# Causal-convolution state-space block with gated norm and gated feed-forward

A Trainium2 kernel in raw Bass, and a series of changes to it. Each change is traced through the code, then its result is given.

The kernel runs in three stages, `prologue`, `heads` and `ffn`, and every engine has its own instruction stream ordered against the others only by semaphores. In `heads` each engine loops over J (G = 8 passes) with two units q per pass, and the wait values are linear in J. The sync engine streams JW = 32 weight tiles per pass through four `w_raw` slots; the scalar engine's `split_hi` and the vector engine's `split_lo` turn each into a high and a low part for `project` or `out_rows`. A unit convolves four channel tiles and then scans eight chunks, with `m_t`, `xdt`, `bcg` and `state` double-buffered by c % 2. PSUM banks 4 to 7 serve first as `U` and then as `GATE`, `EB` and `YD`.

## The inputs

The reference program's inputs, by name, type and shape:

~~~text
L0_attn_hidden_states: float32 [1, 1024, 512]
L0_attn_in_proj_w: float32 [18560, 512]
L0_attn_conv_w: float32 [10240, 1, 4]
L0_attn_conv_b: float32 [10240]
L0_attn_dt_bias: float32 [128]
L0_attn_A_log: float32 [128]
L0_attn_D: float32 [128]
L0_attn_norm_weight: float32 [8192]
L0_attn_out_proj_w: float32 [512, 8192]
L0_ffn_W_gate: float32 [1376, 512]
L0_ffn_W_up: float32 [1376, 512]
L0_ffn_W_down: float32 [512, 1376]
~~~

## The kernel

This version passes the check below. Parts that the changes do not touch are left out, as marked.

~~~python
from contextlib import ExitStack
import concourse.bass as bass
from concourse import mybir
F32 = mybir.dt.float32
F32R = mybir.dt.float32r
BF16 = mybir.dt.bfloat16
ALU = mybir.AluOpType
ACT = mybir.ActivationFunctionType
P = 128
L = 1024
NC = L // P
HID = 512
KC = HID // P
HEADS = 128
HD = 64
G = 8
TAPS = 4
UP = 4
UT = 2 * UP
JT = 2 * UT + G
JW = 2 * UT + 2 * G
BANK = 512
EPS = 1e-5
DFF = 1376
FT = -(-DFF // P)
KR = 24
KS = KR + 12
def wait(eng, sem, value):
    if isinstance(value, int) and value <= 0:
        return
    eng.wait_ge(sem, value)
def project(pe, out, w_hi, w_lo, x_hi, x_lo, cols):
    for kc in range(KC):
        w = slice(kc * P, (kc + 1) * P)
        pe.matmul(out, w_hi[:, w], x_hi[:, kc, cols], start=(kc == 0), stop=False)
        pe.matmul(out, w_hi[:, w], x_lo[:, kc, cols], start=False, stop=False)
        last = pe.matmul(out, w_lo[:, w], x_hi[:, kc, cols], start=False, stop=(kc == KC - 1))
    return last
def out_rows(pe, out, x_hi, x_lo, w_hi, w_lo, rows, first, final):
    pe.matmul(out, x_hi[:, rows], w_hi[:, :], start=first, stop=False)
    pe.matmul(out, x_hi[:, rows], w_lo[:, :], start=False, stop=False)
    return pe.matmul(out, x_lo[:, rows], w_hi[:, :], start=False, stop=final)
def build(nc, x, w_bcdt, w_main, w_ffn, w_down, bc_par, conv_par, norm_w, dt_bias, a_log,
          ident_c, tri_c, after_c, ones_c, rows_c, out):
    ctx = ExitStack()
    with ctx:
        def sb(name, shape, dt, stack=ctx):
            return stack.enter_context(nc.sbuf_tensor(name, shape, dt))
        bcg_dram = nc.dram_tensor("bcg_scratch", (NC, P, G, 3, P), F32, kind="Internal").ap()
        acs_dram = nc.dram_tensor("acs_scratch", (G, G, 3, 2, L), BF16, kind="Internal").ap()
        psum = ctx.enter_context(nc.psum_tensor("psum", [P, 8 * BANK], F32))
        def banks(b, n=1):
            return psum[:, b * BANK:(b + n) * BANK]
# ... lines 54 to 73 left out
def layer_norm_stats(dve, src, stats, mv, sem, base):
    for t in range(NC):
        last = dve.bn_stats(stats[:, t, :], src[:, t, :])
    last.then_inc(sem, 1)
    dve.wait_ge(sem, base + 1)
    for t in range(NC):
        last = dve.bn_aggr(mv[:, t, :], stats[:, t, :])
    last.then_inc(sem, 1)
def prologue(nc, a):
# ... lines 83 to 89 left out
    with ctx:
        def sb(name, shape, dt):
            return ctx.enter_context(nc.sbuf_tensor(name, shape, dt))
        def sem(name):
            return ctx.enter_context(nc.semaphore("p_" + name))
# ... lines 95 to 125 left out
        U = [banks(4, 2), banks(6, 2)]
        TR, GP = banks(0, 2), banks(2, 2)
        with nc.Block() as block:
            @block.sync
            def _(sp):
# ... lines 131 to 140 left out
                for k in range(2):
                    sp.dma_start(cpar[k][:, :], a["bc_par"][k]).then_inc(s_cpar[k], 16)
                sp.wait_ge(s_lo, 1)
                sp.dma_start(w_raw[0][:, :], w_bcdt[2]).then_inc(s_raw[0], 16)
                sp.wait_ge(s_keep, 3)
# ... lines 146 to 151 left out
                def store_bg(g):
                    sp.wait_ge(s_tev, g + 1)
                    sp.dma_start(bcg_dram[:, :, g, 0, :].rearrange("c p n -> p c n"), b_st[:, :, :])\
                      .then_inc(s_stb, 16)
                    sp.wait_ge(s_gmv, g + 1)
                    sp.dma_start(bcg_dram[:, :, g, 2, :].rearrange("c p n -> p c n"), g_st[:, :, :])\
                      .then_inc(s_stg, 16)
                def group(g, more, before):
                    if more:
                        sp.wait_ge(s_lo, 2 * g + 2)
                        sp.dma_start(w_raw[1][:, :], w_bcdt[2 * g + 3]).then_inc(s_raw[1], 16)
                        sp.wait_ge(s_lo, 2 * g + 3)
                        sp.dma_start(w_raw[0][:, :], w_bcdt[2 * g + 4]).then_inc(s_raw[0], 16)
                    if before:
# ... lines 166 to 181 left out
            def split_hi(act, n, slot, raw_count):
                wait(act, s_raw[slot], 16 * raw_count)
                wait(act, s_mm, n - 1)
                act.activation(w_hi[slot][:, :], w_raw[slot][:, :], ACT.Copy).then_inc(s_hi, 1)
            def split_lo(dve, n, slot):
                dve.wait_ge(s_hi, n + 1)
                dve.tensor_tensor(w_lo[slot][:, :], w_raw[slot][:, :], w_hi[slot][:, :].bitcast(F32),
                                  ALU.subtract).then_inc(s_lo, 1)
            @block.scalar
            def _(act):
# ... lines 192 to 216 left out
                def group(g, more, before):
                    split_hi(act, 2 * g + 2, 0, g + 2)
                    for k in range(2):
# ... lines 220 to 228 left out
                        if not k and before:
                            act.wait_ge(s_tr, g)
                            wait(act, s_stb, 16 * (g - 1))
                            act.activation(b_st[:, :, :], TR.rearrange("p (c n) -> p c n", n=P), ACT.Copy)\
                               .then_inc(s_tev, 1)
# ... lines 234 to 246 left out
            def _(dve):
# ... lines 248 to 254 left out
                for t in range(NC):
                    dve.tensor_scalar(xn[:, t, :], x_sb[:, t, :], mv[:, t, 0:1], rstd[:, t:t + 1],
                                      ALU.subtract, ALU.mult).then_inc(s_xn, 1)
                for t in range(NC):
                    dve.wait_ge(s_xh, t + 1)
# ... lines 260 to 268 left out
                def step(ins):
                    soft[0] += 1
                    ins.then_inc(s_soft, 1)
                    dve.wait_ge(s_soft, soft[0])
# ... lines 273 to 285 left out
                dve.scalar_tensor_tensor(adt[:, :, :], dt_s[:, :, :], -1.0,
                                         alog_b[:, :].unsqueeze(1).to_broadcast([P, NC, HEADS]),
                                         ALU.mult, ALU.mult).then_inc(s_adt, 1)
                dve.wait_ge(s_dec, 2)
                dve.tensor_tensor(dtdec[:, :, :], dt_s[:, :, :], m0[:, :, :], ALU.mult)
# ... lines 291 to 296 left out
                def group(g, more, before):
                    split_lo(dve, 2 * g + 2, 0)
                    for k in range(2):
                        m = 2 * g + k
                        if k and before:
                            mask_products(g - 1)
                        taps(m, k)
                        if not k and more:
                            split_lo(dve, 2 * g + 3, 1)
                def taps(m, k):
                    dve.wait_ge(s_tap, m + 1)
                    for s in range(1, TAPS):
                        dve.scalar_tensor_tensor(hb[k][:, s:], U[k][:, :L - s], cpar[k][:, TAPS - 1 - s:TAPS - s],
                                                 hb[k][:, s:], ALU.mult, ALU.add).then_inc(s_taps[s - 1], 1)
                        if s < TAPS - 1:
                            dve.wait_ge(s_taps[s - 1], m + 1)
                def mask_products(g):
                    dve.wait_ge(s_gm, g + 1)
                    wait(dve, s_stg, 16 * g)
                    dve.tensor_tensor(g_st[:, :, :], GP.rearrange("p (c n) -> p c n", n=P),
                                      tri[:, :].unsqueeze(1).to_broadcast([P, NC, P]), ALU.mult)\
                       .then_inc(s_gmv, 1)
# ... lines 319 to 324 left out
            def _(pe):
                pe.wait_ge(s_const, 16)
                for t in range(NC):
# ... lines 328 to 331 left out
                    last.then_inc(s_xt, 1)
                pe.wait_ge(s_lo, 1)
                pe.wait_ge(s_xl, NC)
                for t in range(NC):
# ... lines 336 to 357 left out
                def proj(g, k):
                    n = 2 * g + k + 1
                    pe.wait_ge(s_lo, n + 1)
                    wait(pe, s_cv, 2 * g + k - 1)
                    for h in range(2):
                        last = project(pe, U[k][:, h * BANK:(h + 1) * BANK], w_hi[n0(k)], w_lo[n0(k)],
                                       xT_hi, xT_lo, slice(h * BANK, (h + 1) * BANK))
                    last.then_inc(s_mm, 1)
                def n0(k):
                    return 1 - k
                def products(g):
                    pe.wait_ge(s_silu, 2 * g + 1)
                    wait(pe, s_tev, g)
                    for c in range(NC):
                        last = pe.transpose(TR[:, c * P:(c + 1) * P], hb[0][:, c * P:(c + 1) * P], ident[:, :])
                    last.then_inc(s_tr, 1)
                    pe.wait_ge(s_silu, 2 * g + 2)
                    wait(pe, s_gmv, g)
                    for c in range(NC):
                        cs = slice(c * P, (c + 1) * P)
                        last = pe.matmul(GP[:, cs], hb[0][:, cs], hb[1][:, cs], start=True, stop=True)
                    last.then_inc(s_gm, 1)
# ... lines 380 to 386 left out
def heads(nc, a):
# ... lines 388 to 393 left out
    with ctx:
        def sb(name, shape, dt):
            return ctx.enter_context(nc.sbuf_tensor(name, shape, dt))
        def sem(name):
            return ctx.enter_context(nc.semaphore("h_" + name))
        UC = UP * P
# ... lines 400 to 432 left out
        U = [banks(4, 2), banks(6, 2)]
        TR = banks(0, 2)
        D, GATE, EB, YD, YO, ST = banks(2, 2), [banks(4), banks(5)], banks(6), banks(7), banks(0), banks(1)
        def tok(c):
            return slice(c * P, (c + 1) * P)
        def by_head(t, c, J, q):
            v = t[:, c, bass.ds(16 * J, 16)].rearrange("s (r q i) -> s q i r", r=2, q=2)[:, q]
            return v.unsqueeze(3).to_broadcast([P, UP, 2, HD])
        def pairs(t):
            return t.rearrange("p (i r d) -> p i r d", i=UP, r=2)
        def done8(J, q, c):
            return 16 * J + 8 * q + c
        def done7(J, q, c):
            return 14 * J + 7 * q + c
        def done6(J, q, c):
            return 12 * J + 6 * q + c
        def summed(J, q, i):
            return 7 * J + 4 * q + i
        with nc.Block() as block:
            @block.sync
            def _(sp):
                sp.dma_start(rows_f[:, :], rows_c).then_inc(s_rows, 16)
                def load_w(J, n, src):
                    sp.wait_ge(s_lo, JW * J + max(n - 3, 0))
                    sp.dma_start(w_raw[n % 4][:, :], w_main[J, src]).then_inc(s_raw[n % 4], 16)
                def source(n):
                    return n if n < 2 * UT else 2 * UT + (n - 2 * UT) % G
                def load_bcg(J, q, c):
                    sp.wait_ge(s_yd, done8(J, q, c) - 1 if c >= 2 else done8(J, q, 0))
                    sp.dma_start(bcg[c % 2][:, :, :, :], bcg_dram[c, :, UP * q:UP * q + UP, :, :])\
                      .then_inc(s_bcg[c % 2], 16)
                def unit(J, q):
                    first = UT * q
                    if q == 0:
                        for n in range(UP):
                            load_w(J, n, source(n))
                    for n in range(first + UP, first + UT):
                        load_w(J, n, source(n))
                    sp.wait_ge(s_pat, 3)
                    sp.wait_ge(s_yd, done8(J, q, 0))
                    for i in range(UP):
                        sp.dma_start(sums_mv[i:KR:UP, i, :],
                                     acs_dram[J, UP * q + i].rearrange("a r l -> (a r) l"))\
                          .then_inc(s_sums, 16)
                    for p3 in range(3):
                        lo = KR + UP * p3
                        sp.dma_start(sums_st[lo:lo + UP, :, :], acs_dram[J, UP * q:UP * q + UP, p3, :, :])\
                          .then_inc(s_sums, 16)
                    load_bcg(J, q, 0)
                    load_bcg(J, q, 1)
                    for c in range(NC):
                        if c == 0 and q:
                            sp.wait_ge(s_lo, JW * J + 1)
                            sp.dma_start(nwt[:, :], a["norm_w"][J]).then_inc(s_nwt, 16)
                        if c % 2 == 0:
                            load_w(J, first + UT + c // 2, source(first + UT + c // 2))
                        if c + 2 < NC:
                            load_bcg(J, q, c + 2)
                with sp.Fori(0, G) as J:
                    sp.wait_ge(s_skip, 8 * J)
                    sp.dma_start(cpar[:, :, :], a["conv_par"][J]).then_inc(s_cpar, 16)
                    unit(J, 0)
                    unit(J, 1)
                    for n in range(2 * UT + UP, JW):
                        load_w(J, n, source(n))
            def split_hi(act, J, n):
                s = n % 2
                act.wait_ge(s_raw[n % 4], 16 * (JW // 4) * J + 16 * (n // 4 + 1))
                wait(act, s_mm, JW * J + n - 1 if n else JW * J)
                if n < 2 * UT:
                    ins = act.activation(w_hi[s][:, :], w_raw[n % 4][:, :], ACT.Copy)
                else:
                    ins = act.activation(w_hi[s][:, :], w_raw[n % 4][:, :], ACT.Copy,
                                         scale=nwt[:, (n - 2 * UT) % G:(n - 2 * UT) % G + 1])
                ins.then_inc(s_hi, 1)
            def split_lo(dve, J, n):
                s = n % 2
                dve.wait_ge(s_hi, JW * J + n + 1)
                if n < 2 * UT:
                    ins = dve.tensor_tensor(w_lo[s][:, :], w_raw[n % 4][:, :], w_hi[s][:, :].bitcast(F32),
                                            ALU.subtract)
                else:
                    ins = dve.scalar_tensor_tensor(w_lo[s][:, :], w_raw[n % 4][:, :],
                                                   nwt[:, (n - 2 * UT) % G:(n - 2 * UT) % G + 1],
                                                   w_hi[s][:, :].bitcast(F32), ALU.mult, ALU.subtract)
                ins.then_inc(s_lo, 1)
            @block.scalar
            def _(act):
                def evacuate(J, q, i):
                    act.wait_ge(s_tr, 8 * J + 4 * q + i + 1)
                    if i == 0:
                        act.wait_ge(s_xg, 8 * J + 4 * q)
                    act.activation(hst[:, :, i * P:(i + 1) * P], TR.rearrange("p (c n) -> p c n", n=P), ACT.Copy)\
                       .then_inc(s_tev, 1)
                def exp_sums(J, q, c):
                    act.wait_ge(s_d, done8(J, q, c) + 1)
                    wait(act, s_yd, done8(J, q, c) - 1 if c >= 2 else done8(J, q, 0))
                    act.activation(D, D, ACT.Abs).then_inc(s_dabs, 1)
                    act.wait_ge(s_dabs, done8(J, q, c) + 1)
                    act.activation(m_t[c % 2][:, :, :], D.rearrange("p (r n) -> p r n", r=2), ACT.Exp,
                                   scale=-1.0).then_inc(s_dexp, 1)
                    if c:
                        act.wait_ge(s_e, done7(J, q, c))
                        act.wait_ge(s_t1, done7(J, q, max(c - 2, 0)))
                        act.activation(edec[c % 2][:, :], EB, ACT.Exp).then_inc(s_eexp, 1)
                def unit(J, q):
                    first = UT * q
                    split_hi(act, J, first)
                    if q == 0:
                        act.wait_ge(s_cpar, 16 * J + 16)
                    for i in range(UP):
                        m = 8 * J + 4 * q + i
                        split_hi(act, J, first + i + 1)
                        act.wait_ge(s_mm, JW * J + first + i + 1)
                        if i < 2:
                            act.wait_ge(s_sa, 7 * J + 3 * q)
                        else:
                            act.wait_ge(s_tr, m - 1)
                        act.activation(hb[i % 2][:, :], U[i % 2], ACT.Identity,
                                       bias=cpar[:, 4 * q + i, TAPS:TAPS + 1],
                                       scale=cpar[:, 4 * q + i, TAPS - 1:TAPS]).then_inc(s_tap, 1)
                        if i:
                            evacuate(J, q, i - 1)
                        act.wait_ge(s_cv, m + 1)
                        act.activation(hb[i % 2][:, :], hb[i % 2][:, :], ACT.Silu).then_inc(s_silu, 1)
                        act.wait_ge(s_silu, m + 1)
                        if q == 0 and i == 0:
                            act.wait_ge(s_glo, 16 * J)
                        act.activation(hsc[:, 4 * q + i, :], hb[i % 2][:, :], ACT.Copy,
                                       scale=cpar[:, 4 * q + i, TAPS + 1:TAPS + 2]).then_inc(s_skip, 1)
                    evacuate(J, q, UP - 1)
                    exp_sums(J, q, 0)
                    for c in range(NC):
                        n = first + UP + c // 2
                        if c + 1 < NC:
                            exp_sums(J, q, c + 1)
                        if c % 2 == 0 and c // 2 < UP - 1:
                            split_hi(act, J, n + 1)
                        if c % 2 == 0:
                            act.wait_ge(s_g, 8 * J + 4 * q + c // 2 + 1)
                        else:
                            act.wait_ge(s_mm, JW * J + n + 1)
                        act.wait_ge(s_xdt, done8(J, q, c) + 1)
                        act.wait_ge(s_xdec, done7(J, q, min(c + 1, NC - 1)))
                        act.activation(hst[:, c, :], GATE[c % 2], ACT.Copy).then_inc(s_gev, 1)
                    def square(i):
                        act.wait_ge(s_xg, 8 * J + 4 * q + i + 1)
                        if q == 0 and i == 0:
                            act.wait_ge(s_rp, J)
                        elif i >= 2:
                            act.wait_ge(s_sa, summed(J, q, i - 2))
                        dst = sq_acc if q == 0 and i == 0 else hb[i % 2]
                        act.activation(dst[:, :], hsc[:, 4 * q + i, :], ACT.Square).then_inc(s_sq, 1)
                    act.wait_ge(s_gev, done8(J, q, NC))
                    for i in range(UP):
                        g = hst[:, 2 * i:2 * i + 2, :]
                        act.activation(g, g, ACT.Silu).then_inc(s_gs, 1)
                        if i:
                            square(i - 1)
                    square(UP - 1)
                with act.Fori(0, G) as J:
                    unit(J, 0)
                    unit(J, 1)
                    act.wait_ge(s_nwt, 16 * J + 16)
                    split_hi(act, J, 2 * UT)
                    for k in range(2 * G):
                        half, i = divmod(k, G)
                        if k + 1 < 2 * G:
                            split_hi(act, J, 2 * UT + k + 1)
                        wait(act, s_mm, JW * J + 2 * UT + max(k - 1, 0))
                        act.activation(g_hi[k % 2][:, :], hsc[:, i, half * BANK:(half + 1) * BANK], ACT.Copy)\
                           .then_inc(s_ghi, 1)
                        if k == 3:
                            act.wait_ge(s_rv, J + 1)
                            act.activation(rs[:, :], rs[:, :], ACT.Sqrt).then_inc(s_rq, 1)
            @block.vector
            def _(dve):
                dve.wait_ge(s_rows, 16)
                dve.tensor_copy(sums_mv[:, :, :], rows_f[:, 0:4].unsqueeze(2).to_broadcast([KS, UP, L]))\
                   .then_inc(s_pat, 1)
                dve.tensor_copy(sums_st[:, :, :], rows_f[:, 4:6].unsqueeze(2).to_broadcast([KS, 2, L]))\
                   .then_inc(s_pat, 1)
                dve.tensor_copy(half_st[:, :].rearrange("k (r d) -> k r d", r=2),
                                rows_f[:, 6:8].unsqueeze(2).to_broadcast([KS, 2, HD])).then_inc(s_pat, 1)
                def scale_dt(J, q, c):
                    if c == 0:
                        dve.wait_ge(s_tev, 8 * J + 4 * q + UP)
                    dve.wait_ge(s_yd, done8(J, q, max(c - 1, 0)))
                    dve.tensor_tensor(pairs(xdt[c % 2][:, :]), pairs(hst[:, c, :]), by_head(dt_s, c, J, q),
                                      ALU.mult).then_inc(s_xdt, 1)
                def decay_products(J, q, c):
                    dve.wait_ge(s_dexp, done8(J, q, c) + 1)
                    dve.wait_ge(s_bcg[c % 2], 16 * (8 * J + 4 * q + c // 2 + 1))
                    v = m_t[c % 2][:, :, :].rearrange("p r (i l) -> p r i l", i=UP)
                    dve.tensor_tensor(v, v, bcg[c % 2][:, :, 2, :].unsqueeze(1).to_broadcast([P, 2, UP, P]),
                                      ALU.mult).then_inc(s_m, 1)
                def unit(J, q):
                    first = UT * q
                    split_lo(dve, J, first)
                    for i in range(UP):
                        m = 8 * J + 4 * q + i
                        split_lo(dve, J, first + i + 1)
                        dve.wait_ge(s_tap, m + 1)
                        for s in range(1, TAPS):
                            dve.scalar_tensor_tensor(hb[i % 2][:, s:], U[i % 2][:, :L - s],
                                                     cpar[:, 4 * q + i, TAPS - 1 - s:TAPS - s],
                                                     hb[i % 2][:, s:], ALU.mult, ALU.add)\
                               .then_inc(s_taps[s - 1], 1)
                            if s < TAPS - 1:
                                dve.wait_ge(s_taps[s - 1], m + 1)
                    scale_dt(J, q, 0)
                    decay_products(J, q, 0)
                    dve.wait_ge(s_skip, 8 * J + 4 * q + UP)
                    for c in range(NC):
                        y = hsc[:, 4 * q:4 * q + UP, tok(c)]
                        n = first + UP + c // 2
                        if c + 1 < NC:
                            scale_dt(J, q, c + 1)
                        if c:
                            dve.wait_ge(s_yo, done7(J, q, c))
                            dve.wait_ge(s_eexp, done7(J, q, c))
                            wait(dve, s_y2, done7(J, q, c - 1))
                            dve.tensor_tensor(y_off[:, :], YO, edec[c % 2][:, :], ALU.mult).then_inc(s_t1, 1)
                        if c < NC - 1:
                            dve.wait_ge(s_s, done7(J, q, c + 1))
                            if c:
                                dve.wait_ge(s_carry, done6(J, q, c))
                                ins = dve.tensor_tensor(state[(c + 1) % 2][:, :], carried[:, :], ST, ALU.add)
                            else:
                                ins = dve.tensor_copy(state[1][:, :], ST)
                            ins.then_inc(s_state, 1)
                        dve.wait_ge(s_yd, done8(J, q, c) + 1)
                        dve.tensor_tensor(y, y, YD.rearrange("p (i l) -> p i l", i=UP), ALU.add)\
                           .then_inc(s_y1, 1)
                        if c % 2 == 0 and c // 2 < UP - 1:
                            split_lo(dve, J, n + 1)
                        if c + 1 < NC:
                            decay_products(J, q, c + 1)
                        if c:
                            dve.wait_ge(s_y1, done8(J, q, c) + 1)
                            dve.wait_ge(s_t1, done7(J, q, c))
                            dve.tensor_tensor(y, y, y_off[:, :].rearrange("p (i l) -> p i l", i=UP), ALU.add)\
                               .then_inc(s_y2, 1)
                    dve.wait_ge(s_y1, done8(J, q, NC))
                    dve.wait_ge(s_y2, done7(J, q, NC - 1))
                    for i in range(UP):
                        dve.wait_ge(s_gs, 8 * J + 4 * q + i + 1)
                        y = hsc[:, 4 * q + i, :]
                        dve.tensor_tensor(y, y, hst[:, 2 * i:2 * i + 2, :].rearrange("p c n -> p (c n)"),
                                          ALU.mult).then_inc(s_xg, 1)
                def add_rows(J, half):
                    dve.wait_ge(s_mm, JW * J + 2 * UT + G * (half + 1))
                    for t in range(4):
                        row = 4 * half + t
                        last = dve.scalar_tensor_tensor(acc[:, row, :], banks(4 - 4 * half + t), rs[:, row:row + 1],
                                                        acc[:, row, :], ALU.mult, ALU.add)
                    last.then_inc(s_acc, 1)
                with dve.Fori(0, G) as J:
# ... lines 691 to 693 left out
                    for k in range(2 * G):
# ... lines 695 to 700 left out
                        if k == 2:
                            dve.wait_ge(s_rp, J + 1)
                            dve.tensor_scalar(rs[:, :], banks(0)[:, 0:NC], 1.0 / (G * P), EPS,
                                              ALU.mult, ALU.add).then_inc(s_rv, 1)
                        if k == 6:
                            dve.wait_ge(s_rq, J + 1)
# ... lines 707 to 713 left out
            def _(pool):
                def scale_decay(J, q, c):
                    if c == 0:
                        pool.wait_ge(s_tev, 8 * J + 4 * q + UP)
                    pool.wait_ge(s_s, done7(J, q, max(c - 1, 0)))
                    pool.tensor_tensor(pairs(xdec[c % 2][:, :]), pairs(hst[:, c, :]), by_head(dtdec, c, J, q),
                                       ALU.mult).then_inc(s_xdec, 1)
                def unit(J, q):
                    scale_decay(J, q, 0)
                    for c in range(NC - 1):
                        if c + 1 < NC - 1:
                            scale_decay(J, q, c + 1)
                        if c:
                            pool.wait_ge(s_state, done7(J, q, c))
                            pool.tensor_tensor(pairs(carried[:, :]), pairs(state[c % 2][:, :]),
                                               by_head(ealast, c, J, q), ALU.mult).then_inc(s_carry, 1)
                    for i in range(0 if q else 1, UP):
                        pool.wait_ge(s_sq, 8 * J + 4 * q + i + 1)
                        pool.wait_ge(s_sa, summed(J, q, i - 1))
                        pool.tensor_tensor(sq_acc[:, :], sq_acc[:, :], hb[i % 2][:, :], ALU.add)\
                            .then_inc(s_sa, 1)
# ... lines 735 to 738 left out
            def _(pe):
                def transposes(J, q, i):
# ... lines 741 to 744 left out
                    elif i == 0:
                        pe.wait_ge(s_t1, done7(J, q, 0))
                        pe.wait_ge(s_state, done7(J, q, 0))
                    else:
                        pe.wait_ge(s_tev, m)
# ... lines 750 to 752 left out
                def sum_decays(J, q, c):
                    pe.wait_ge(s_dexp, done8(J, q, c))
                    for r in range(2):
                        last = pe.matmul(banks(2 + r), sums_st[:, r, tok(c)], sums_mv[:, :, tok(c)],
                                         start=True, stop=True)
                    last.then_inc(s_d, 1)
                def sum_starts(J, q, c):
                    pe.wait_ge(s_eexp, done7(J, q, c - 1))
                    pe.matmul(EB, half_st[:, :], sums_mv[:, :, tok(c)], start=True, stop=True).then_inc(s_e, 1)
                def unit(J, q):
                    first = UT * q
                    for i in range(UP):
                        n = first + i
                        if i >= 2:
                            pe.wait_ge(s_cv, 8 * J + 4 * q + i - 1)
                        elif q == 0 and i == 0:
                            pe.wait_ge(s_acc, 2 * J)
                        elif i == 0:
                            pe.wait_ge(s_gev, done8(J, q, 0))
                            pe.wait_ge(s_y1, done8(J, q, 0))
                            pe.wait_ge(s_eexp, done7(J, q, 0))
                        pe.wait_ge(s_lo, JW * J + n + 1)
                        for h in range(2):
                            last = project(pe, U[i % 2][:, h * BANK:(h + 1) * BANK], w_hi[n % 2], w_lo[n % 2],
                                           xT_hi, xT_lo, slice(h * BANK, (h + 1) * BANK))
                        last.then_inc(s_mm, 1)
                        if i:
                            transposes(J, q, i - 1)
                    pe.wait_ge(s_sums, 16 * 7 * (2 * J + q + 1))
                    pe.wait_ge(s_pat, 3)
                    sum_decays(J, q, 0)
                    transposes(J, q, UP - 1)
                    for c in range(NC):
                        n = first + UP + c // 2
                        b, s = bcg[c % 2], c % 2
                        pe.wait_ge(s_bcg[s], 16 * (8 * J + 4 * q + c // 2 + 1))
                        if c:
                            pe.wait_ge(s_state, done7(J, q, c))
                            pe.wait_ge(s_t1, done7(J, q, c - 1))
                            for i in range(UP):
                                last = pe.matmul(YO[:, tok(i)], state[s][:, tok(i)], b[:, i, 1, :],
                                                 start=True, stop=True)
                            last.then_inc(s_yo, 1)
                        else:
                            pe.wait_ge(s_tev, 8 * J + 4 * q + UP)
                        if c < NC - 1:
                            pe.wait_ge(s_xdec, done7(J, q, c + 1))
                            for i in range(UP):
                                last = pe.matmul(ST[:, tok(i)], b[:, i, 0, :], xdec[s][:, tok(i)],
                                                 start=True, stop=True)
                            last.then_inc(s_s, 1)
                        pe.wait_ge(s_m, done8(J, q, c) + 1)
                        pe.wait_ge(s_xdt, done8(J, q, c) + 1)
                        if c:
                            pe.wait_ge(s_y1, done8(J, q, c))
                        for i in range(UP):
                            for r in range(2):
                                x0 = i * P + r * HD
                                last = pe.matmul(YD[r * HD:(r + 1) * HD, tok(i)], xdt[s][:, x0:x0 + HD],
                                                 m_t[s][:, r, tok(i)], start=True, stop=True)
                        last.then_inc(s_yd, 1)
                        if c + 1 < NC:
                            pe.wait_ge(s_dexp, done8(J, q, c) + 1)
                            sum_decays(J, q, c + 1)
                            sum_starts(J, q, c + 1)
                        if c >= 2:
                            pe.wait_ge(s_gev, done8(J, q, c) - 1)
                        pe.wait_ge(s_lo, JW * J + n + 1)
                        last = project(pe, GATE[s], w_hi[n % 2], w_lo[n % 2], xT_hi, xT_lo,
                                       slice(s * BANK, (s + 1) * BANK))
                        last.then_inc(s_mm if s else s_g, 1)
                with pe.Fori(0, G) as J:
                    unit(J, 0)
                    unit(J, 1)
                    pe.wait_ge(s_gev, done8(J, 1, NC))
                    pe.wait_ge(s_y1, done8(J, 1, NC))
                    pe.wait_ge(s_eexp, done7(J, 1, NC - 1))
                    for k in range(2 * G):
                        half, i = divmod(k, G)
                        if k == G:
                            pe.wait_ge(s_rv, J + 1)
                        pe.wait_ge(s_glo, 16 * J + k + 1)
                        pe.wait_ge(s_lo, JW * J + 2 * UT + k + 1)
                        for t in range(4):
                            last = out_rows(pe, banks(4 - 4 * half + t), g_hi[k % 2], g_lo[k % 2],
                                            w_hi[k % 2], w_lo[k % 2], tok(t), i == 0, i == G - 1)
                        last.then_inc(s_mm, 1)
                        if k == 1:
                            pe.wait_ge(s_sa, summed(J, 1, UP - 1))
                            pe.wait_ge(s_t1, done7(J, 1, NC - 1))
                            pe.wait_ge(s_state, done7(J, 1, NC - 1))
                            for t in range(NC):
                                last = pe.matmul(banks(0)[:, t:t + 1], sq_acc[:, tok(t)], ones[:, 0:1],
                                                 start=True, stop=True)
                            last.then_inc(s_rp, 1)
def ffn(nc, a):
# ... lines 849 to 853 left out
    with ctx:
        def sb(name, shape, dt):
            return ctx.enter_context(nc.sbuf_tensor(name, shape, dt))
        def sem(name):
            return ctx.enter_context(nc.semaphore("f_" + name))
# ... lines 859 to 867 left out
        NT = 2 * FT
        NW = NT + 2 * FT
        with nc.Block() as block:
            @block.sync
            def _(sp):
                for t in range(NC):
                    sp.dma_start(x_sb[:, t, :], x[t * P:(t + 1) * P, :]).then_inc(s_x, 16)
                for n in range(NW):
                    wait(sp, s_lo, n - 3)
                    src = w_ffn[n] if n < NT else w_down[(n - NT) % FT]
                    sp.dma_start(w_raw[n % 4][:, :], src).then_inc(s_raw[n % 4], 16)
                for half in range(2):
                    sp.wait_ge(s_out, half + 1)
                    for t in range(4 * half, 4 * half + 4):
                        sp.dma_start(out[t * P:(t + 1) * P, :], x_sb[:, t, :]).then_inc(s_x, 16)
                sp.wait_ge(s_x, 16 * 2 * NC)
            @block.scalar
            def _(act):
                def split_hi(n):
                    if n >= NW:
                        return
                    act.wait_ge(s_raw[n % 4], 16 * (n // 4 + 1))
                    wait(act, s_mm, n - 1)
                    act.activation(w_hi[n % 2][:, :], w_raw[n % 4][:, :], ACT.Copy).then_inc(s_hi, 1)
                for k in range(2):
# ... lines 893 to 900 left out
                for f in range(FT):
                    act.wait_ge(s_mm, 2 * f + 1)
                    wait(act, s_h, f - 1)
                    act.activation(hb[f % 2][:, :], banks(4 * (f % 2), 2), ACT.Silu).then_inc(s_silu, 1)
                    split_hi(2 * f + 2)
                    split_hi(2 * f + 3)
                for k in range(2 * FT):
                    half, f = divmod(k, FT)
                    wait(act, s_mm, NT + k - 1 if k >= 2 else 0)
                    act.wait_ge(s_h, f + 1)
                    act.activation(g_hi[k % 2][:, :], h_ff[:, f, half * BANK:(half + 1) * BANK], ACT.Copy)\
# ... lines 912 to 919 left out
            def _(dve):
                links = [0]
                def step(ins):
                    links[0] += 1
                    ins.then_inc(s_ln, 1)
                    dve.wait_ge(s_ln, links[0])
                def split_lo(n):
                    if n >= NW:
                        return
                    dve.wait_ge(s_hi, n + 1)
                    dve.tensor_tensor(w_lo[n % 2][:, :], w_raw[n % 4][:, :], w_hi[n % 2][:, :].bitcast(F32),
                                      ALU.subtract).then_inc(s_lo, 1)
                def normalise(t, dst, src):
                    return dve.tensor_scalar(dst, src, mv[:, t, 0:1], rstd[:, t:t + 1], ALU.subtract, ALU.mult)
# ... lines 934 to 995 left out
            def _(pe):
# ... lines 997 to 1003 left out
                for f in range(FT):
                    for k in range(2):
                        n = 2 * f + k
                        pe.wait_ge(s_lo, n + 1)
                        wait(pe, s_h, f - 1)
                        for h in range(2):
                            last = project(pe, banks(4 * (f % 2) + 2 * k + h), w_hi[n % 2], w_lo[n % 2],
# ... lines 1011 to 1013 left out
                for k in range(2 * FT):
                    half, f = divmod(k, FT)
                    pe.wait_ge(s_glo, k + 1)
                    pe.wait_ge(s_lo, NT + k + 1)
                    for t in range(4):
                        last = out_rows(pe, banks(4 - 4 * half + t), g_hi[k % 2], g_lo[k % 2], w_hi[k % 2],
                                        w_lo[k % 2], slice(t * P, (t + 1) * P), f == 0, f == FT - 1)
                    last.then_inc(s_mm, 1)
def kernel(**inputs):
# ... lines 1023 to 1028 left out
    def pairs_first(v):
        v = v.reshape((G, 2, 2, UP, HD) + v.shape[1:])
        v = v.transpose((0, 2, 3, 1, 4) + tuple(range(5, v.ndim)))
        return v.reshape((G, 2, UP, P) + v.shape[5:])
    def tiles(w):
        n = w.shape[0]
        return np.ascontiguousarray(w.reshape(n, P, KC, P).transpose(0, 3, 2, 1).reshape(n, P, KC * P))
# ... lines 1036 to 1042 left out
    def channels(v):
        b = v[inter:].reshape(2, G, P, -1).swapaxes(0, 1).reshape(2 * G, P, -1)
        return b, pairs_first(v[:inter]).reshape(G, 2 * UP, P, -1).swapaxes(1, 2)
# ... lines 1046 to 1075 left out
    aps = [nc.dram_tensor(n, v.shape, F32, kind="ExternalInput").ap() for n, v in arrays.items()]
    out = nc.dram_tensor("out", (L, hid), F32, kind="ExternalOutput").ap()
# ... lines 1078 to 1081 left out
~~~

## The check

Each version is built for the chip and then run in the instruction-level simulator with its race detector on. The run must end, and the outputs must be finite and agree with the reference within bounds. A version can fail by a data race (a PSUM bank conflict among them), a semaphore race, a deadlock, NaN or inf, wrong values, a read of memory that it has not written, or a refusal by the build. The simulator fills memory that was never written with NaN and refuses most reads of bytes that still belong to an earlier tile.

## Change 1, to the kernel above

~~~diff
--- before.py
+++ after.py
@@ -623,9 +623,10 @@
                 def decay_products(J, q, c):
                     dve.wait_ge(s_dexp, done8(J, q, c) + 1)
                     dve.wait_ge(s_bcg[c % 2], 16 * (8 * J + 4 * q + c // 2 + 1))
-                    v = m_t[c % 2][:, :, :].rearrange("p r (i l) -> p r i l", i=UP)
-                    dve.tensor_tensor(v, v, bcg[c % 2][:, :, 2, :].unsqueeze(1).to_broadcast([P, 2, UP, P]),
-                                      ALU.mult).then_inc(s_m, 1)
+                    for r in range(2):
+                        v = m_t[c % 2][:, r, :].rearrange("p (i l) -> p i l", i=UP)
+                        last = dve.scalar_tensor_tensor(v, v, 1.0, bcg[c % 2][:, :, 2, :], ALU.min, ALU.mult)
+                    last.then_inc(s_m, 1)
                 def unit(J, q):
                     first = UT * q
                     split_lo(dve, J, first)
~~~

In decay_products the single multiply of m_t by the masked products in slice 2 of bcg becomes two scalar_tensor_tensor instructions, one per r, each taking the minimum with 1.0 before the multiply. Two things are to be checked: whether the one s_m increment on the second instruction covers the writes to both halves of m_t, and whether the minimum with 1.0 leaves every value in m_t as it was.

`decay_products` issues the r = 0 and r = 1 instructions back to back on VectorE, and `last.then_inc(s_m, 1)` hangs on r = 1. The reader is the tensor engine, which passes `pe.wait_ge(s_m, done8(J, q, c) + 1)` before its YD matmuls read `m_t[s][:, r, tok(i)]` for both r. The Trainium skill's PSUM page states that VectorE's queue is strict FIFO and that an engine-attached increment fires on completion. The r = 0 half is therefore covered too, and `s_m` still rises once per chunk, eight per unit, as `done8` counts.

The values come from `act.activation(D, D, ACT.Abs)` and then an Exp with `scale=-1.0`. The exponent is -|D|, never above 0, so the result lies between 0 and 1 and the minimum returns it. A table result a few units in the last place above 1.0 becomes exactly 1.0, which moves it only by that rounding. The two instructions cover 2 x 512 elements per partition, the same 1024 products as the single multiply.

Verdict: it passes the check.

Result: the version passed the check.

## Change 2, to the kernel above

~~~diff
--- before.py
+++ after.py
@@ -463,10 +463,7 @@
                       .then_inc(s_bcg[c % 2], 16)
                 def unit(J, q):
                     first = UT * q
-                    if q == 0:
-                        for n in range(UP):
-                            load_w(J, n, source(n))
-                    for n in range(first + UP, first + UT):
+                    for n in range(first, first + UP):
                         load_w(J, n, source(n))
                     sp.wait_ge(s_pat, 3)
                     sp.wait_ge(s_yd, done8(J, q, 0))
@@ -481,11 +478,8 @@
                     load_bcg(J, q, 0)
                     load_bcg(J, q, 1)
                     for c in range(NC):
-                        if c == 0 and q:
-                            sp.wait_ge(s_lo, JW * J + 1)
-                            sp.dma_start(nwt[:, :], a["norm_w"][J]).then_inc(s_nwt, 16)
                         if c % 2 == 0:
-                            load_w(J, first + UT + c // 2, source(first + UT + c // 2))
+                            load_w(J, first + UP + c // 2, source(first + UP + c // 2))
                         if c + 2 < NC:
                             load_bcg(J, q, c + 2)
                 with sp.Fori(0, G) as J:
@@ -493,7 +487,9 @@
                     sp.dma_start(cpar[:, :, :], a["conv_par"][J]).then_inc(s_cpar, 16)
                     unit(J, 0)
                     unit(J, 1)
-                    for n in range(2 * UT + UP, JW):
+                    sp.wait_ge(s_lo, JW * J + 1)
+                    sp.dma_start(nwt[:, :], a["norm_w"][J]).then_inc(s_nwt, 16)
+                    for n in range(2 * UT, JW):
                         load_w(J, n, source(n))
             def split_hi(act, J, n):
                 s = n % 2
~~~

The sync engine now loads each unit's weight tiles without running UP tiles ahead, and loads nwt after both units. Two things are to be checked: whether load_w of tile first + UP + 1, placed after load_bcg(J, q, 3), can issue without needing work queued behind that tile's split_lo, and whether nwt is rewritten only after its last readers of the previous pass.

In pass 0, unit 0, the sync engine now issues tiles 0 to 3, then `load_bcg` 0 and 1, tile 4, `load_bcg` 2, `load_bcg` 3, and only then tile 5. `load_bcg(J, q, 3)` waits for `s_yd` at `done8(J, q, 3) - 1`, which is 2, so the YD group of chunk 1 must have finished. That group waits for `s_m` at 2, the second `decay_products`. On the vector engine, that call stands after `split_lo(dve, J, n + 1)` in the c = 0 trip, where n + 1 = 5.

`split_lo` of tile 5 waits for `s_hi` at 6, and `split_hi` of tile 5 waits for `s_raw[1]` at 32. Slot 1 holds only tile 1's 16, because tile 5 is behind `load_bcg` 3. The circle closes: scalar engine on sync, sync on tensor, tensor on vector, vector on scalar.

The `nwt` load waits for `s_lo` at 32J + 1, after all 32 splits of the earlier pass, so its readers are done. The queue never gets that far.

Verdict: it deadlocks.

Result: the version deadlocked.

~~~text
DeadlockException: Deadlock detected!
simulate(): machine quiescent with 6 timeline(s) still parked — deadlock:
  Core 0: ACT waits for SP, SP waits for PE, PE waits for DVE, DVE waits for ACT.
  The program has branches, so an instruction said to be still to come may never run.
  Core 0: ACT is stuck at I-1311 (EventSemaphore, just before kernel.py:499): h_raw1 (Sem139) is 16 and must be >= 32. SP I-857 (DMACopy, kernel.py:457) adds 16 on each pass of its loop, and SP is stuck in that loop at I-924; 7 more instructions would add to it.
  Core 0: SP is stuck at I-924 (DMACopy, kernel.py:462): h_yd (Sem172) is 1 and must be >= 2. PE I-2993 (Matmult, kernel.py:807) adds 1 on each pass of its loop, and PE is stuck in that loop at I-3033; 15 more instructions would add to it.
[cut]
~~~

## Change 3, to the kernel above

~~~diff
--- before.py
+++ after.py
@@ -463,10 +463,7 @@
                       .then_inc(s_bcg[c % 2], 16)
                 def unit(J, q):
                     first = UT * q
-                    if q == 0:
-                        for n in range(UP):
-                            load_w(J, n, source(n))
-                    for n in range(first + UP, first + UT):
+                    for n in range(first, first + UP):
                         load_w(J, n, source(n))
                     sp.wait_ge(s_pat, 3)
                     sp.wait_ge(s_yd, done8(J, q, 0))
~~~

At the start of each unit the sync engine now loads tiles first to first + UP - 1, in place of the earlier loads that ran UP tiles ahead. Two things are to be checked: whether every tile that split_hi consumes is loaded exactly once and in order through w_raw, and whether load_w of tile first + UT can meet its wait on s_lo from the tiles loaded before it.

In unit 0 the first loop of the sync engine now loads tiles 0 to 3. The loop over c is unchanged and loads `first + UT + c // 2`, tiles 8 to 11. Unit 1 opens with 8 to 11 again and continues with 16 to 19. Tiles 4 to 7 and 12 to 15 have no load at all, while `split_hi` on the scalar engine takes every n in order. The sequence through `w_raw` is broken from tile 4 on.

In pass 0, `load_w` of tile 8 waits for `s_lo` at 8 - 3 = 5. Tiles 0 to 3 bring `s_lo` to 4, and the fifth increment is `split_lo` of tile 4. That waits for `s_hi` at 5, the `split_hi` of tile 4, which waits for `s_raw[0]` at 16 * (4 // 4 + 1) = 32. Slot 0 has received only tile 0's 16, and its next load in the sync queue is tile 8. Sync waits for vector, vector for scalar, scalar for sync, and none of the three can move.

Verdict: it deadlocks.

Result: the version deadlocked.

~~~text
DeadlockException: Deadlock detected!
simulate(): machine quiescent with 6 timeline(s) still parked — deadlock:
  Core 0: ACT waits for SP, SP waits for DVE, DVE waits for ACT.
  The program has branches, so an instruction said to be still to come may never run.
  Core 0: ACT is stuck at I-1218 (EventSemaphore, just before kernel.py:500): h_raw0 (Sem138) is 16 and must be >= 32. SP I-851 (DMACopy, kernel.py:457) adds 16 on each pass of its loop, and SP is stuck in that loop at I-5730; 6 more instructions would add to it.
  Core 0: SP is stuck at I-5730 (FusedRegOps, just before kernel.py:457): h_lo (Sem143) is 4 and must be >= 5. DVE I-1765 (TensorTensor, kernel.py:509) adds 1 on each pass of its loop, and DVE is stuck in that loop at I-1807; 31 more instructions would add to it.
[cut]
~~~
